# Edge-MLP stage: gather completion split into two half-group semaphores, with the waits of the pool and tensor queues rearranged

A Trainium2 kernel in raw Bass, reviewed for correctness before it was run.

## The reference

~~~python
import numpy as np
import jax
import jax.numpy as jnp
def _softmax(x, axis=-1):
    return jax.nn.softmax(x, axis=axis)
def _gelu(x):
    return jax.nn.gelu(x, approximate=True)
def _silu(x):
    return jax.nn.silu(x)
def _sigmoid(x):
    return jax.nn.sigmoid(x)
def _layernorm(x, axis=-1, eps=1e-05):
    m = jnp.mean(x, axis=axis, keepdims=True)
    v = jnp.var(x, axis=axis, keepdims=True)
    return (x - m) / jnp.sqrt(v + eps)
def _scatter_add(tgt, idx, src, axis=0):
    return tgt.at[idx].add(src)
def _segment_sum(src, seg, n):
    return jax.ops.segment_sum(src, seg, n)
kernel_name = 'mk_gnn_resnorm_d4_gnn_r8_edce85'
def setup_inputs(seed: int=0):
    np.random.seed(seed)
    _w = jnp.asarray
    def _rec_inputs():
        import jax
        import jax.numpy as jnp
        _gk = jax.random.key(seed)
        x = -0.0001006 + 1 * jax.random.normal(jax.random.fold_in(_gk, 1), (12500, 48), jnp.float32)
        src = jax.random.randint(jax.random.fold_in(_gk, 2), (200000,), 0, 12500, jnp.int32)
        dst = jax.random.randint(jax.random.fold_in(_gk, 3), (200000,), 0, 12500, jnp.int32)
        _o = jnp.argsort(dst, stable=True)
        src = src[_o]
        dst = dst[_o]
        edge_attr_16 = 0.000196303 + 1.00016 * jax.random.normal(jax.random.fold_in(_gk, 12), (200000, 16), jnp.float32)
        edge_weight = jax.random.uniform(jax.random.fold_in(_gk, 14), (200000,), jnp.float32, 0.0, 1)
        return (x, src, dst, edge_attr_16, edge_weight)
    x, src, dst, edge_attr_16, edge_weight = _rec_inputs()
    def _L0_gnn_setup():
        import jax, jax.numpy as jnp
        import numpy as np
        K = 10
        ALPHA = 0.1
        N_NODES = 12500
        N_EDGES = 200000
        D_FEAT = 48
        key = jax.random.key(seed)
        k1, k2, k3, k4 = jax.random.split(key, 4)
        feat = jax.random.normal(k1, (N_NODES, D_FEAT), dtype=jnp.float32)
        edge_weight = jax.random.uniform(k2, (N_EDGES,), dtype=jnp.float32)
        src = jax.random.randint(k3, (N_EDGES,), 0, N_NODES, dtype=jnp.int32)
        dst = jax.random.randint(k4, (N_EDGES,), 0, N_NODES, dtype=jnp.int32)
        return {'feat': feat, 'edge_weight': edge_weight, 'src': src, 'dst': dst}
    _L0_gnn_all = _L0_gnn_setup()
    _L0_gnn_in = {k: v for k, v in _L0_gnn_all.items() if k in ()}
    del _L0_gnn_all
    def _L1_gnn_setup():
        import jax, jax.numpy as jnp
        import numpy as np
        N_NODES = 12500
        N_EDGES = 200000
        N_FEAT = 48
        N_EDGE_FEAT = 16
        HIDDEN = 128
        key = jax.random.key(seed)
        ks = jax.random.split(key, 8)
        tot = 2 * N_FEAT + N_EDGE_FEAT
        s1 = 1.0 / np.sqrt(tot)
        s2 = 1.0 / np.sqrt(HIDDEN)
        return {'x': jax.random.normal(ks[0], (N_NODES, N_FEAT), dtype=jnp.float32), 'edge_index': jax.random.randint(ks[1], (2, N_EDGES), 0, N_NODES, dtype=jnp.int64), 'edge_feat': jax.random.normal(ks[2], (N_EDGES, N_EDGE_FEAT), dtype=jnp.float32), 'W1': jax.random.normal(ks[3], (tot, HIDDEN), dtype=jnp.float32) * s1, 'b1': jnp.zeros((HIDDEN,), dtype=jnp.float32), 'W2': jax.random.normal(ks[4], (HIDDEN, HIDDEN), dtype=jnp.float32) * s2, 'b2': jnp.zeros((HIDDEN,), dtype=jnp.float32), 'W3': jax.random.normal(ks[5], (HIDDEN, N_FEAT), dtype=jnp.float32) * s2, 'b3': jnp.zeros((N_FEAT,), dtype=jnp.float32)}
    _L1_gnn_all = _L1_gnn_setup()
    _L1_gnn_in = {k: v for k, v in _L1_gnn_all.items() if k in ('W1', 'b1', 'W2', 'b2', 'W3', 'b3')}
    del _L1_gnn_all
    def _L2_gnn_setup():
        import jax, jax.numpy as jnp
        import numpy as np
        N_NODES = 6250
        N_EDGES = 200000
        D_IN = 48
        D_OUT = 48
        key = jax.random.key(seed)
        k1, k2, k3, k4 = jax.random.split(key, 4)
        features = jax.random.normal(k1, (N_NODES, D_IN), dtype=jnp.float32)
        src = jax.random.randint(k2, (N_EDGES,), 0, N_NODES, dtype=jnp.int64)
        dst = jax.random.randint(k3, (N_EDGES,), 0, N_NODES, dtype=jnp.int64)
        std = np.sqrt(2.0 / (D_IN + D_OUT))
        W = jax.random.normal(k4, (D_OUT, D_IN), dtype=jnp.float32) * std
        b = jnp.zeros((D_OUT,), dtype=jnp.float32)
        return {'features': features, 'src': src, 'dst': dst, 'W': W, 'b': b}
    _L2_gnn_all = _L2_gnn_setup()
    _L2_gnn_in = {k: v for k, v in _L2_gnn_all.items() if k in ('W', 'b')}
    del _L2_gnn_all
    def _L3_gnn_setup():
        import jax, jax.numpy as jnp
        import numpy as np
        N_NODES = 12500
        N_EDGES = 200000
        IN_CH = 48
        OUT_CH = 48
        BN_EPS = 1e-05
        key = jax.random.key(seed)
        k1, k2, k3, k4 = jax.random.split(key, 4)
        x = jax.random.normal(k1, (N_NODES, IN_CH), dtype=jnp.float32)
        edge_index = jax.random.randint(k2, (2, N_EDGES), 0, N_NODES, dtype=jnp.int32)
        W = jax.random.normal(k3, (IN_CH, OUT_CH), dtype=jnp.float32) * (1.0 / np.sqrt(IN_CH))
        b = jnp.zeros((OUT_CH,), dtype=jnp.float32)
        gamma = jnp.ones((OUT_CH,), dtype=jnp.float32)
        beta = jnp.zeros((OUT_CH,), dtype=jnp.float32)
        return {'x': x, 'edge_index': edge_index, 'W': W, 'b': b, 'gamma': gamma, 'beta': beta}
    _L3_gnn_all = _L3_gnn_setup()
    _L3_gnn_in = {k: v for k, v in _L3_gnn_all.items() if k in ('W', 'b', 'gamma', 'beta')}
    del _L3_gnn_all
    return {'x': x, 'src': src, 'dst': dst, 'edge_attr_16': edge_attr_16, 'edge_weight': edge_weight, 'L1_gnn_W1': _L1_gnn_in['W1'], 'L1_gnn_b1': _L1_gnn_in['b1'], 'L1_gnn_W2': _L1_gnn_in['W2'], 'L1_gnn_b2': _L1_gnn_in['b2'], 'L1_gnn_W3': _L1_gnn_in['W3'], 'L1_gnn_b3': _L1_gnn_in['b3'], 'L2_gnn_W': _L2_gnn_in['W'], 'L2_gnn_b': _L2_gnn_in['b'], 'L3_gnn_W': _L3_gnn_in['W'], 'L3_gnn_b': _L3_gnn_in['b'], 'L3_gnn_gamma': _L3_gnn_in['gamma'], 'L3_gnn_beta': _L3_gnn_in['beta']}
def reference(x, src, dst, edge_attr_16, edge_weight, L1_gnn_W1, L1_gnn_b1, L1_gnn_W2, L1_gnn_b2, L1_gnn_W3, L1_gnn_b3, L2_gnn_W, L2_gnn_b, L3_gnn_W, L3_gnn_b, L3_gnn_gamma, L3_gnn_beta):
    import jax
    import jax.numpy as jnp
    def _L0_gnn_ref(feat, edge_weight, src, dst):
        import jax, jax.numpy as jnp
        import numpy as np
        K = 10
        ALPHA = 0.1
        N_NODES = 12500
        N_EDGES = 200000
        D_FEAT = 48
        n = feat.shape[0]
        feat_0 = feat
        def step(f, _):
            msg = f[src] * edge_weight[:, None]
            agg = jax.ops.segment_sum(msg, dst, num_segments=n)
            f = (1.0 - ALPHA) * agg + ALPHA * feat_0
            return (f, None)
        out, _ = jax.lax.scan(step, feat, None, length=K)
        return out
    def _L1_gnn_ref(x, edge_index, edge_feat, W1, b1, W2, b2, W3, b3):
        import jax, jax.numpy as jnp
        import numpy as np
        N_NODES = 12500
        N_EDGES = 200000
        N_FEAT = 48
        N_EDGE_FEAT = 16
        HIDDEN = 128
        source = edge_index[0]
        target = edge_index[1]
        edge = jnp.concatenate([x[source], x[target], edge_feat], axis=-1)
        h = jax.nn.relu(edge @ W1 + b1)
        h = jax.nn.relu(h @ W2 + b2)
        message = h @ W3 + b3
        n = x.shape[0]
        msum = jax.ops.segment_sum(message, target, num_segments=n)
        cnt = jax.ops.segment_sum(jnp.ones((target.shape[0],), dtype=x.dtype), target, num_segments=n)
        update = msum / jnp.maximum(cnt, 1.0)[:, None]
        return x + update
    def _L2_gnn_ref(features, src, dst, W, b):
        import jax, jax.numpy as jnp
        import numpy as np
        N_NODES = 6250
        N_EDGES = 200000
        D_IN = 48
        D_OUT = 48
        n = features.shape[0]
        ones = jnp.ones(src.shape[0], dtype=features.dtype)
        out_deg = jax.ops.segment_sum(ones, src, num_segments=n)
        in_deg = jax.ops.segment_sum(ones, dst, num_segments=n)
        ci = jax.lax.rsqrt(jnp.maximum(out_deg, 1.0))
        cj = jax.lax.rsqrt(jnp.maximum(in_deg, 1.0))
        msg = features[src] * ci[src][:, None]
        agg = jax.ops.segment_sum(msg, dst, num_segments=n) * cj[:, None]
        h = jnp.where(in_deg[:, None] > 0, agg, features)
        out = jax.nn.relu(h @ W.T + b)
        return out
    def _L3_gnn_ref(x, edge_index, W, b, gamma, beta):
        import jax, jax.numpy as jnp
        import numpy as np
        N_NODES = 12500
        N_EDGES = 200000
        IN_CH = 48
        OUT_CH = 48
        BN_EPS = 1e-05
        N = x.shape[0]
        loops = jnp.arange(N, dtype=edge_index.dtype)
        src = jnp.concatenate([edge_index[0], loops])
        dst = jnp.concatenate([edge_index[1], loops])
        deg = jax.ops.segment_sum(jnp.ones_like(dst, dtype=x.dtype), dst, num_segments=N)
        dinv = jax.lax.rsqrt(deg)
        norm = dinv[src] * dinv[dst]
        h = x @ W
        msg = h[src] * norm[:, None]
        agg = jax.ops.segment_sum(msg, dst, num_segments=N) + b
        mean = jnp.mean(agg, axis=0)
        var = jnp.mean(jnp.square(agg - mean), axis=0)
        y = (agg - mean) * jax.lax.rsqrt(var + BN_EPS) * gamma + beta
        return jax.nn.relu(y)
    edge_index = jnp.stack([src, dst])
    x = _layernorm(x + _L0_gnn_ref(x, edge_weight, src, dst), axis=-1)
    x = _layernorm(x + _L1_gnn_ref(x, edge_index, edge_attr_16, L1_gnn_W1, L1_gnn_b1, L1_gnn_W2, L1_gnn_b2, L1_gnn_W3, L1_gnn_b3), axis=-1)
    x = _layernorm(x + _L2_gnn_ref(x, src, dst, L2_gnn_W, L2_gnn_b), axis=-1)
    x = _layernorm(x + _L3_gnn_ref(x, edge_index, L3_gnn_W, L3_gnn_b, L3_gnn_gamma, L3_gnn_beta), axis=-1)
    return x
_drawn_inputs = setup_inputs
def setup_inputs(seed=0):
    import zlib
    import numpy as np
    out = dict(_drawn_inputs(seed))
    spreads = {'L1_gnn_b1': (0.0, 0.1),
     'L1_gnn_b2': (0.0, 0.1),
     'L1_gnn_b3': (0.0, 0.1),
     'L2_gnn_b': (0.0, 0.1),
     'L3_gnn_b': (0.0, 0.1),
     'L3_gnn_gamma': (1.0, 0.2),
     'L3_gnn_beta': (0.0, 0.1)}
    factors = {}
    for name, (base, spread) in spreads.items():
        noise = np.random.default_rng([zlib.crc32(name.encode()), seed]).standard_normal(out[name].shape)
        drawn = base * np.exp(spread * noise) if base else spread * noise
        out[name] = jnp.asarray(drawn.astype(out[name].dtype))
    for name, factor in factors.items():
        out[name] = (out[name] * factor).astype(out[name].dtype)
    return out
~~~

## The kernel before

This version passed the check below.

Parts that the change does not touch are left out, as marked.

~~~python
from contextlib import ExitStack
import concourse.bass as bass
from concourse import mybir
P = 128
TILES = 8
SLOTS = 4
GROUP = P * TILES
WIN = 2 * P
F32 = mybir.dt.float32
BF16 = mybir.dt.bfloat16
FP8 = mybir.dt.float8e4
I32 = mybir.dt.int32
ALU = mybir.AluOpType
ACT = mybir.ActivationFunctionType
AX = mybir.AxisListType.X
HOPS = 10
START = 4
HC2 = 64
ALPHA = 0.1
EPS = 1e-5
CAP = 32
QB4 = P // CAP
NSRC = (18, 16, 16, 16, 16, 16)
NTILE = (18, 16, 16, 16, 16, 17)
OVR = 1
def build(nc, x, src, dst, edge_attr, edge_weight, W1, b1, W2, b2, W3, b3, L2_W, L2_b,
          L3_W, L3_b, gamma, beta, out):
    N, D = x.shape
    E = src.shape[0]
    DE = edge_attr.shape[1]
    H = W2.shape[0]
    KS = D + DE
    NB = -(-N // P)
    NFULL = N // P
    NREST = N - NFULL * P
    GFULL = E // GROUP
    EREST = E - GFULL * GROUP
    TP = EREST // TILES
    NG = -(-E // GROUP)
    NG += -NG % SLOTS
    WINDOWS = -(-NB // 2)
    HALF = TILES // 2
    HC = H + 1
    assert EREST % TILES == 0 and sum(NSRC) == NB and NB % 7 == 0
    NGRP = -(-NB // QB4)
    NSB = NB + 1
    SLOTW = NGRP * NSB
    NBATCH = len(NSRC)
    FIRST_TILE = [sum(NTILE[:b]) for b in range(NBATCH)]
    G_COLS = [n * P // 4 for n in NSRC]
    BATCH_COLS = [g + n * P // 2 for g, n in zip(G_COLS, NTILE)]
    BATCH_AT = [sum(BATCH_COLS[:b]) for b in range(NBATCH)]
    ROW_COLS = sum(BATCH_COLS)
    KEYS = 2 * NB
    ctx = ExitStack()
    with ctx:
        def sb(name, shape, dt=F32):
            return ctx.enter_context(nc.sbuf_tensor(name, shape, dt))
        def pb(name, shape, dt=F32):
            return ctx.enter_context(nc.psum_tensor(name, shape, dt))
        sems_by_name = {}
        def sem(name):
            if name not in sems_by_name:
                sems_by_name[name] = ctx.enter_context(nc.semaphore(name))
            return sems_by_name[name]
        def stage():
            held, names = ExitStack(), {}
            def local(name):
                if name not in names:
                    names[name] = held.enter_context(nc.semaphore(name))
# ... lines 71 to 94 left out
        TMP_COLS = max(NB * D, 2 * 2 * HALF * P + 2 * HALF * P + HALF * (3 * H + 1) + 2 * P)
        A_TMP = (NB + 1) * HC
        A_HOT = A_TMP + TMP_COLS
        A_PARTS = A_HOT + SLOTS * TILES * WIN // 2
        A_MSG = A_PARTS + SLOTS * TILES * 3 * D // 2
        A_END = 30144
# ... lines 101 to 130 left out
        table = nc.dram_tensor("node_table", (NB * P, D), F32).ap()
        table_v = table.rearrange("(p b) f -> p b f", p=P)
        in_order = nc.dram_tensor("node_rows", ((NB + 1) * P, D), F32).ap()
        gs = nc.dram_tensor("onehots", (NGRP * P, ROW_COLS), F32).ap()
# ... lines 135 to 159 left out
        with nc.Block() as block:
# ... lines 161 to 173 left out
            LOADS = 32 if TP else 16
            XLOADS = 32 if NREST else 16
# ... lines 176 to 324 left out
        KW = P + 2
        CHUNKS = -(-NG * TILES // P)
# ... lines 327 to 344 left out
        key_rows = nc.dram_tensor("key_rows", (CHUNKS * P, P), BF16).ap()
# ... lines 346 to 352 left out
        with nc.Block() as block:
# ... lines 354 to 408 left out
            def _(sp):
                FULL_ROWS = NG * TILES // P
                LAST_ROWS = NG * TILES - FULL_ROWS * P
# ... lines 412 to 624 left out
        def aggregate_block(weighted):
            TG = SLOTS
# ... lines 627 to 631 left out
            with nc.Block() as block:
# ... lines 633 to 635 left out
                def _(act):
# ... lines 637 to 642 left out
                    with act.Fori(0, turns) as t:
                        for j in range(TG):
# ... lines 645 to 648 left out
                            else:
                                act.wait_ge(gathered[u], n * (16 * TILES) + 16 * TILES)
                            nc.scalar.copy(parts48[:, u, :, 0:D], msg[:, u, :, :]).then_inc(high, 1)
                            act.wait_ge(rest, l + 1)
                            nc.scalar.copy(parts48[:, u, :, D:2 * D], msg[:, u, :, :]).then_inc(middle, 1)
                @block.gpsimd
                def _(pool):
                    def claim(t, j):
                        l, u, n = at(t, j)
                        pool.wait_ge(idx_ready[u], n + 1)
                        pool.wait_ge(summed[u], n + 1)
                        pool.sem_inc(taken, 1)
                    def gather(u, k):
                        pool.indirect_dma_start(
                            out=msg[:, u, k, :], out_offset=None, in_=table,
                            in_offset=bass.IndirectOffsetOnAxis(ap=idx[:, u, k:k + 1], axis=0),
                        ).then_inc(gathered[u], 16)
                    with pool.Fori(0, turns) as t:
                        for j in range(TG):
# ... lines 668 to 671 left out
                def _(dve):
                    nc.vector.tensor_scalar(base[:, :], base0[:, :], sweep0[:, 0:1], None, ALU.add).then_inc(window, 1)
                    dve.wait_ge(window, 1)
                    nc.vector.tensor_scalar(base_blk[:, :], base[0:1, :], 1.0 / P, None, ALU.mult).then_inc(window, 1)
                    nc.vector.tensor_scalar(sweep0[:, :], sweep0[:, :], float(WIN), None, ALU.add).then_inc(window, 1)
                    dve.wait_ge(window, 3)
                    dve.wait_ge(window, 2)
                    def make_onehots(t, j):
                        l, u, n = at(t, j)
                        g = l
                        dve.wait_ge(summed[u], n + 1)
                        nc.vector.tensor_scalar(dloc[:, u, :], dst_f[:, bass.ds(g, 1), :].rearrange("p a k -> p (a k)"),
                                                base[:, bass.ds(g, 1)], None, ALU.subtract).then_inc(step, 1)
                        if weighted:
                            nc.vector.tensor_copy(wl[:, u, :], wgt[:, bass.ds(g, 1), :].rearrange("p a k -> p (a k)")).then_inc(step, 1)
                        dve.wait_ge(step, (l + 1) * nstep)
                        onehots(onehot_b[:, u, :, :], dloc[:, u, :]).then_inc(hot_ready[u], 1)
                    def add_sums(t, j):
                        l, u, n = at(t, j)
                        blk = dve.value_load(base_blk[0:1, bass.ds(l, 1)], min_val=0, max_val=NB - 1)
                        here = acc[:, bass.ds(blk * D, 2 * D)].rearrange("p (a f) -> p a f", a=2)
                        dve.wait_ge(summed[u], n + 2)
                        for c in range(3):
                            dve.wait_ge(added, l * 3 + (c + START))
                            nc.vector.tensor_tensor(here, here, ps[u % 2][:, :, c * D:(c + 1) * D], ALU.add).then_inc(added, 1)
                    make_onehots(0, 0)
                    with dve.Fori(0, turns) as t:
                        for j in range(TG):
                            l, u, n = at(t, j)
                            make_onehots(t, j + 1)
                            if weighted:
                                dve.wait_ge(gathered[u], n * (16 * TILES) + 16 * TILES)
                                nc.vector.tensor_tensor(msg[:, u, :, :], msg[:, u, :, :], wl[:, u, :].unsqueeze(2).broadcast_to([P, TILES, D]),
                                                        ALU.mult).then_inc(scaled, 1)
# ... lines 706 to 715 left out
                def _(pe):
# ... lines 717 to 719 left out
                    with pe.Fori(0, turns) as t:
                        for j in range(TG):
                            l, u, n = at(t, j)
                            pe.wait_ge(hot_ready[u], n + 1)
                            pe.wait_ge(parts_ready, l + 1)
                            pe.wait_ge(added, l * 3 + (START - 3))
                            for k in range(TILES):
                                for h in range(2):
                                    m = nc.tensor.matmul(ps[u % 2][:, h, 0:3 * D], onehot_b[:, u, k, h * P:(h + 1) * P], parts48[:, u, k, :],
                                                         start=k == 0, stop=k == TILES - 1)
                            m.then_inc(summed[u], 1)
            clear([*idx_ready, *hot_ready, *summed, step, window, taken, added, scaled, high, rest, middle, parts_ready], gathered)
        def aggregate_all(weighted):
# ... lines 733 to 790 left out
        def place_slots():
# ... lines 792 to 801 left out
            with nc.Block() as block:
                @block.scalar
                def _(act):
                    with act.Fori(0, NG // 2) as t:
                        for u in range(2):
                            g = t * 2 + u
                            act.wait_ge(summed, g + 1)
                            act.sem_inc(free_seen, 1)
                            nc.scalar.copy(value_now[:, u, :], slot_val[:, bass.ds(g, 1), HALF:TILES, :].rearrange("p a k v -> p (a k v)")).then_inc(value_picked, 1)
                            act.wait_ge(value_picked, g + 1)
                            act.sem_inc(free_seen, 1)
# ... lines 813 to 819 left out
                def _(dve):
# ... lines 821 to 824 left out
                    def make_values(g, u):
                        shape = [P, HALF, 2, 2 * CAP]
                        dve.wait_ge(row_hot, g + 1)
                        dve.wait_ge(summed, g + 1)
                        nc.vector.tensor_tensor(values[u][:, 0:HALF, :, :], by_row[u][:, :, 0:HALF].rearrange("p n k -> p k n").unsqueeze(2).broadcast_to(shape),
                                                slot_val[:, bass.ds(g, 1), 0:HALF, :].rearrange("p a k v -> p (a k) v").unsqueeze(3).broadcast_to(shape),
                                                ALU.mult).then_inc(valued, 1)
                    def make_tiles(g, u):
                        shape = [P, TILES, NSB]
                        dve.wait_ge(summed, g + 1)
                        nc.vector.tensor_tensor(by_tile[u], iota[:, 0:NSB].unsqueeze(1).broadcast_to(shape),
                                                src_tile[:, bass.ds(g, 1), :].rearrange("p a k -> p (a k)").unsqueeze(2).broadcast_to(shape),
                                                ALU.is_equal).then_inc(tile_hot, 1)
                    def add_slots(g, u):
                        blk = dve.value_load(base_blk[0:1, bass.ds(g, 1)], min_val=0, max_val=NB - 1)
                        here = slots[:, bass.ds(blk * NSB, NSB)]
                        dve.wait_ge(summed, g + 3)
                        dve.wait_ge(placed, g + 3)
                        nc.vector.tensor_tensor(here, here, banks[:, u, 0:NSB], ALU.add).then_inc(placed, 1)
# ... lines 844 to 868 left out
                def _(pe):
                    pe.sem_inc(summed, 2)
                    with pe.Fori(0, NG // 2) as t:
                        for u in range(2):
# ... lines 873 to 877 left out
                            for k in range(TILES):
                                m = nc.tensor.matmul(banks[:, u, 0:NSB], values[u][:, k, :, :].rearrange("p v n -> p (v n)"), by_tile[u][:, k, :],
                                                     start=k == 0, stop=k == TILES - 1)
                            m.then_inc(summed, 1)
            clear([prepared, valued_a, value_picked, free_seen, tile_hot, row_hot, valued, summed, placed])
            plane = [part(9900 + i * SLOTW, SLOTW) for i in range(4)]
# ... lines 884 to 952 left out
            ACT_B = NBATCH - 1
            ACT_TILES = slice(FIRST_TILE[ACT_B], FIRST_TILE[ACT_B] + NTILE[ACT_B])
# ... lines 955 to 1045 left out
        PW = 3 * D // 2
        x_rest = part(4800, 4800)
        next_rest = part(9600, 4800)
        MP_AT, RING_AT = 14400, 19776
        THIRDS = [range(i, i + NBATCH // 3) for i in range(0, NBATCH, NBATCH // 3)]
# ... lines 1051 to 1065 left out
        S_COLS = [n * P // 2 for n in NTILE]
        G_AT = [RING_AT + sum(G_COLS[:b]) for b in range(NBATCH)]
        S_AT = [RING_AT + sum(G_COLS) + sum(S_COLS[:b]) for b in range(NBATCH)]
# ... lines 1069 to 1071 left out
        SUM_PARTS = (slice(0, D), slice(D, 3 * D, 2), slice(D + 1, 3 * D, 2))
        X_AHEAD = NBATCH // 3
        LATE = NBATCH - 1
        EARLY_GROUPS = -(-FIRST_TILE[LATE] // QB4)
        LAST_TILE = (NGRP - 1) * QB4
        assert EARLY_GROUPS < NGRP - 3 and LAST_TILE > FIRST_TILE[LATE]
        def spmm(x_raw, frm, hops):
# ... lines 1079 to 1093 left out
            MOVES = NBATCH + 1
# ... lines 1095 to 1447 left out
        HQ = HALF * P
        HD = D + 1
        P3 = 3 * HD
        NPARTS = 4
        assert KS == HC2
        AT = SLOTS * TILES * KS
        HT = AT + SLOTS * TILES * DE
# ... lines 1455 to 1460 left out
            assert l1_at[0] <= A_END
            return part(l1_at[0] - n, n, dt)
        hot = l1_part(SLOTS * TILES * P // 2, BF16).rearrange("p (u k n) -> p u k n", u=SLOTS, k=TILES)
        hotT = l1_part(2 * HQ).rearrange("p (q e) -> p q e", q=2)
        rowsT = l1_part(2 * HQ).rearrange("p (q e) -> p q e", q=2)
        h1T = l1_part(2 * HQ).rearrange("p (q e) -> p q e", q=2)
        h2T = l1_part(4 * HQ).rearrange("p (q e) -> p q e", q=4)
        parts = l1_part(NPARTS * TILES * P3 // 2, BF16).rearrange("p (q k f) -> p q k f", q=NPARTS, k=TILES)
        rest = l1_part(2 * TILES * D).rearrange("p (q k f) -> p q k f", q=2, k=TILES)
        gsum = l1_part(HD)
        gsplit = l1_part(2 * HD).rearrange("p (a f) -> p a f", a=2)
        side = l1_part(2 * (NG + 1)).rearrange("p (g a) -> p g a", a=2)
        dst_rows = l1_part(SLOTS * GROUP).bitcast(I32).rearrange("p (u e) -> p u e", u=SLOTS)
        xwin = l1_part(SLOTS * D).rearrange("p (u f) -> p u f", u=SLOTS)
        keys = l1_part(NG * TILES).rearrange("p (g k) -> p g k", k=TILES)
        beyond = l1_part(NG * TILES).rearrange("p (g k) -> p g k", k=TILES)
        off_w = l1_part(NG * TILES).rearrange("p (g k) -> p g k", k=TILES)
        dst_mod = beyond.bitcast(I32)
        first_w = l1_part(NG + 1)
        row_w = l1_part(NG + 1)
        first_at = l1_part(NG + 1).bitcast(I32)
        psT2 = [banks[:, v, :] for v in range(2)]
        ps12 = [banks[:, 2 + v, :] for v in range(2)]
        ps22 = [banks[:, 4 + v, :] for v in range(2)]
        psM = banks[:, 6, 0:TILES * D].rearrange("p (k f) -> p k f", k=TILES)
        totals = banks[:, 7, 0:P3]
        L_LIN1, L_LIN2, L_MAP, L_HOT, L_SUM, L_DONE = 2, 4, 7, 8, 10, 11
        gathered, attr_in, dst_in, xwin_in, idx_ready = (slot_sems(f"l1_{n}") for n in ("gathered", "attr", "dst", "xwin", "idx"))
        (window, taken, dloc_ready, attr_placed, hotT_ready, hot_ready, transposed, rowsT_ready, lin1, h1T_ready, lin2, h2T_ready,
         mapped, hi_ready, rest_ready, mid_ready, lo_ready, summed, added, split_up, folded) = (
            sem(f"l1_{n}") for n in ("window", "taken", "dloc", "attr_placed", "hotT", "onehot", "transposed", "rowsT", "lin1", "h1T", "lin2",
                                     "h2T", "mapped", "hi", "rest", "mid", "lo", "summed", "added", "split", "folded"))
        NT = NG // SLOTS
        QT = 2 * SLOTS
        FREE = 2 * SLOTS
        HEAD = 2
        assert NT > HEAD + 2
        def when(eng, s, n):
            if not isinstance(n, int) or n > 0:
                eng.wait_ge(s, n)
        def live(q):
            return not isinstance(q, int) or 0 <= q < 2 * NG
        def half_steps(eng, step, looped, last):
            def turn(q0, g0, t0):
                for i in range(QT):
                    step(i, lambda lag: (q0(i - lag), g0((i - lag) // 2), t0((i - lag) // QT)))
            for tt in range(HEAD):
                turn(lambda n: tt * QT + n, lambda n: tt * SLOTS + n, lambda n: tt + n)
            with eng.Fori(0, looped) as t:
                turn(lambda n: t * QT + (HEAD * QT + n), lambda n: t * SLOTS + (HEAD * SLOTS + n), lambda n: t + (HEAD + n))
            for tt in range(looped + HEAD, NT):
                turn(lambda n: tt * QT + n, lambda n: tt * SLOTS + n, lambda n: tt + n)
            for i in range(last):
                step(i, lambda lag: (2 * NG + i - lag, NG + (i - lag) // 2, NT + (i - lag) // QT))
        with nc.Block() as block:
            @block.vector
            def _(dve):
                nc.vector.memset(sweep0[:, :], 0.0)
                nc.vector.memset(f01_raw[:, AT:HT], 0.0)
        with nc.Fori(0, sweeps1):
            with nc.Block() as block:
                @block.sync
                def _(sp):
                    def load_dst(g, u, p, free):
                        when(sp, hotT_ready, free)
                        sp.dma_start(dst_rows[:, u, 0:p * TILES],
                                     dst[bass.ds(g * GROUP, p * TILES)].rearrange("(a e) -> a e", a=1).broadcast_to([P, p * TILES])).then_inc(dst_in[u], 16)
                    def load_xwin(g, u, free):
                        at = sp.value_load(first_at[0:1, bass.ds(g, 1)], min_val=0, max_val=NB * P - 1)
                        when(sp, transposed, free)
                        sp.dma_start(xwin[:, u, :], in_order[bass.ds(at, P), :]).then_inc(xwin_in[u], 16)
                    def load_attr(g, u, p, free):
                        sp.wait_ge(attr_placed, free)
                        sp.dma_start(attr[0:p, u, :, :].rearrange("p k f -> p (k f)"),
                                     edge_attr[bass.ds(g * GROUP, p * TILES), :].rearrange("(p k) f -> p (k f)", k=TILES)).then_inc(attr_in[u], 16)
                    sp.wait_ge(window, 6)
                    for u in range(SLOTS):
                        load_dst(u, u, P, 0)
                        load_xwin(u, u, 0)
                        load_attr(u, u, P, u + 1)
                    with sp.Fori(0, NT - 2) as t:
                        for u in range(SLOTS):
                            g = t * SLOTS + (SLOTS + u)
                            load_dst(g, u, P, t * QT + (2 * u + 2))
                            load_xwin(g, u, t * QT + (2 * u + 2 + FREE))
                            load_attr(g, u, P, t * SLOTS + (SLOTS + u + 1))
                    for u in range(SLOTS):
                        g = (NT - 1) * SLOTS + u
                        at, p = (g, P) if g < GFULL else (g, TP) if g == GFULL and TP else (0, P if GFULL else TP)
                        load_dst(at, u, p, 2 * g - 6)
                        load_xwin(g, u, 2 * g - 6 + FREE)
                        load_attr(at, u, p, g + 1)
                @block.gpsimd
                def _(pool):
                    with pool.Fori(0, NT) as t:
                        for u in range(SLOTS):
                            pool.wait_ge(idx_ready[u], t + 1)
                            pool.wait_ge(transposed, t * QT + (2 * u + 2))
                            pool.sem_inc(taken, 1)
                            for k in range(TILES):
                                pool.indirect_dma_start(
                                    out=rows[:, u, k, 0:D], out_offset=None, in_=table,
                                    in_offset=bass.IndirectOffsetOnAxis(ap=idx[:, u, k:k + 1], axis=0),
                                ).then_inc(gathered[u], 16)
                @block.scalar
                def _(act):
                    def set_indices(g, u):
                        nc.scalar.copy(idx[:, u, :], src_i[:, bass.ds(g, 1), :].rearrange("p a k -> p (a k)")).then_inc(idx_ready[u], 1)
                    for u in range(SLOTS):
                        set_indices(u, u)
                    def step(i, at):
                        q3, g3, q2, g2, q1, (q, g, t) = at(L_MAP)[0], at(L_MAP)[1], at(L_LIN2)[0], at(L_LIN2)[1], at(L_LIN1)[0], at(0)
                        now, w, r = i % 2, (i - L_MAP) // 2 % NPARTS, (i - L_MAP) // 2 % 2
                        if live(q3) and now:
                            when(act, mapped, g3 + 1)
                            when(act, summed, g3 - (NPARTS - 1))
                            nc.scalar.copy(parts[:, w, :, 0:D], psM).then_inc(hi_ready, 1)
                        if live(q2):
                            when(act, lin2, q2 + 1)
                            when(act, mapped, g2 - 1)
                            nc.scalar.activation(h2T[:, i % 4, :], ps22[now], ACT.Relu, bias=b2_c[:, 0:1]).then_inc(h2T_ready, 1)
                        if live(q3) and now:
                            when(act, rest_ready, g3 + 1)
                            nc.scalar.copy(parts[:, w, :, HD:HD + D], rest[:, r, :, :]).then_inc(mid_ready, 1)
                        if live(q1):
                            when(act, lin1, q1 + 1)
                            when(act, lin2, q1 - 1)
                            nc.scalar.activation(h1T[:, now, :], ps12[now], ACT.Relu, bias=b1_c[:, 0:1]).then_inc(h1T_ready, 1)
                        if live(q):
                            when(act, transposed, q + (FREE + 1))
                            when(act, lin1, q - 1)
                            nc.scalar.copy(rowsT[:, now, :], psT2[now]).then_inc(rowsT_ready, 1)
                            if now:
                                set_indices(g + SLOTS, i // 2)
                    half_steps(act, step, NT - HEAD, L_MAP - 1)
                @block.vector
                def _(dve):
                    n = [0]
                    def link(ins):
                        n[0] += 1
                        ins.then_inc(window, 1)
                        dve.wait_ge(window, n[0])
                    link(nc.vector.memset(banks[:, 0:2, :], 0.0))
                    link(nc.vector.memset(parts[:, :, :, D:HD], 1.0))
# ... lines 1605 to 1624 left out
                    def turn_dst(q, g, t, u, j):
# ... lines 1626 to 1628 left out
                        nc.vector.tensor_scalar(hotT[:, j, :].rearrange("p (k e) -> p k e", k=HALF), mine,
                                                row_w[:, bass.ds(g, 1)], None, ALU.is_equal).then_inc(hotT_ready, 1)
                    def place_attr(q, g, t, u):
                        when(dve, attr_in[u], t * 16 + 16)
                        when(dve, transposed, q + 2)
                        nc.vector.tensor_copy(rows[:, u, :, D:KS], attr[:, u, :, :]).then_inc(attr_placed, 1)
                    def make_onehots(q, g, t, u):
                        when(dve, summed, g - (SLOTS - 1))
                        nc.vector.tensor_copy(dloc[:, u, :], keys[:, bass.ds(g, 1), :].rearrange("p a k -> p (a k)")).then_inc(dloc_ready, 1)
                        when(dve, dloc_ready, g + 1)
                        for k in range(TILES):
                            m = nc.vector.tensor_scalar(hot[:, u, k, :], iota_b[:, 0:P], dloc[:, u, k:k + 1], None, ALU.is_equal)
                        m.then_inc(hot_ready, 1)
                    def step(i, at):
                        (q3, g3, _), next_half, next_group, hot_group, done = at(L_MAP), at(-1), at(-2), at(L_HOT), at(L_DONE)
                        now, other, w, r = i % 2, (i + 1) % 2, (i - L_MAP) // 2 % NPARTS, (i - L_MAP) // 2 % 2
                        if live(q3) and now:
                            when(dve, hi_ready, g3 + 1)
                            when(dve, lo_ready, g3 - 1)
                            nc.vector.tensor_tensor(rest[:, r, :, :], psM, parts[:, w, :, 0:D], ALU.subtract).then_inc(rest_ready, 1)
                        if live(next_half[0]):
                            turn_dst(*next_half, (i + 1) // 2 % SLOTS, other)
# ... lines 1651 to 1654 left out
                        if live(q3) and now:
                            when(dve, mid_ready, g3 + 1)
                            nc.vector.tensor_tensor(parts[:, w, :, 2 * HD:2 * HD + D], rest[:, r, :, :], parts[:, w, :, HD:HD + D],
                                                    ALU.subtract).then_inc(lo_ready, 1)
                        if live(done[0]) and now:
                            q, g, t = done
                            when(dve, summed, g + 1)
                            when(dve, folded, g)
                            nc.vector.tensor_reduce(gsum, totals.rearrange("p (c f) -> p f c", c=3), AX, ALU.add).then_inc(added, 1)
                            blk = dve.value_load(base_blk[0:1, bass.ds(g, 1)], min_val=0, max_val=NB - 1)
                            here = acc[:, bass.ds(blk * HD, 2 * HD)].rearrange("p (a f) -> p a f", a=2)
                            when(dve, added, g + 1)
                            nc.vector.tensor_tensor(gsplit, gsum.unsqueeze(1).broadcast_to([P, 2, HD]),
                                                    side[:, bass.ds(g, 1), :].rearrange("p a c -> p (a c)").unsqueeze(2).broadcast_to([P, 2, HD]),
                                                    ALU.mult).then_inc(split_up, 1)
                            when(dve, split_up, g + 1)
                            nc.vector.tensor_tensor(here, here, gsplit, ALU.add).then_inc(folded, 1)
                    place_attr(0, 0, 0, 0)
                    turn_dst(0, 0, 0, 0, 0)
                    half_steps(dve, step, NT - HEAD - 1, L_DONE - 1)
                @block.tensor
                def _(pe):
                    pe.sem_inc(transposed, FREE)
                    def step(i, at):
                        (q4, g4, _), (q3, g3, _), q2, q1, (q, g, t) = at(L_SUM), at(L_MAP), at(L_LIN2)[0], at(L_LIN1)[0], at(0)
                        now = i % 2
                        if live(q3) and now:
                            when(pe, h2T_ready, q3 + 2)
                            when(pe, rest_ready, g3)
                            for k in range(TILES):
                                m = nc.tensor.matmul(psM[:, k, :], h2T[:, (i - L_MAP + k // HALF) % 4, k % HALF * P:(k % HALF + 1) * P], W3_s[:, :],
                                                     start=True, stop=True)
                            m.then_inc(mapped, 1)
                        if live(q2):
                            when(pe, h1T_ready, q2 + 1)
                            when(pe, h2T_ready, q2 - 1)
                            nc.tensor.matmul(ps22[now], W2_s[:, :], h1T[:, now, :], start=True, stop=True).then_inc(lin2, 1)
                        if live(q1):
                            when(pe, rowsT_ready, q1 + 1)
                            when(pe, h1T_ready, q1 - 1)
                            nc.tensor.matmul(ps12[now], W1_s[:, :], rowsT[:, now, :], start=True, stop=True).then_inc(lin1, 1)
                        if live(q):
                            u = i // 2
                            if not now:
                                pe.wait_ge(gathered[u], t * (16 * TILES) + 16 * TILES)
                                pe.wait_ge(xwin_in[u], t * 16 + 16)
                                pe.wait_ge(attr_placed, g + (SLOTS + 1))
                            pe.wait_ge(hotT_ready, q + 1)
                            when(pe, rowsT_ready, q - 1)
                            nc.tensor.matmul(psT2[now][HC2:HC2 + D, :], xwin[:, u, :], hotT[:, now, :], start=True, stop=True, skip_group_check=True)
                            for k in range(HALF):
                                m = nc.tensor.transpose(psT2[now][0:KS, k * P:(k + 1) * P], rows[:, u, HALF * now + k, :], ident[:, :])
                            m.then_inc(transposed, 1)
                        if live(q4) and not now:
                            when(pe, added, g4)
                            when(pe, hot_ready, g4 + 1)
                            when(pe, lo_ready, g4 + 1)
                            for k in range(TILES):
                                m = nc.tensor.matmul(totals, hot[:, (i - L_SUM) // 2 % SLOTS, k, :], parts[:, (i - L_SUM) // 2 % NPARTS, k, :],
                                                     start=k == 0, stop=k == TILES - 1)
                            m.then_inc(summed, 1)
                    half_steps(pe, step, NT - HEAD, L_SUM - 1)
            clear([*attr_in, *dst_in, *xwin_in, *idx_ready, window, taken, dloc_ready, attr_placed, hotT_ready, hot_ready, transposed, rowsT_ready,
                   lin1, h1T_ready, lin2, h2T_ready, mapped, hi_ready, rest_ready, mid_ready, lo_ready, summed, added, split_up, folded], gathered)
        wide = [P, NB, D]
        def steps(body):
            step, asked, rooted = sem("steps_step"), sem("steps_asked"), sem("steps_rooted")
            roots = []
            with nc.Block() as block:
                @block.vector
                def _(dve):
                    n = [0]
                    def link(ins):
                        n[0] += 1
                        ins.then_inc(step, 1)
                        dve.wait_ge(step, n[0])
                    def root(v):
                        roots.append((n[0], v))
                        dve.sem_inc(asked, 1)
                        dve.wait_ge(rooted, len(roots))
                        link(nc.vector.reciprocal(v, v))
                    body(link, root)
                @block.scalar
                def _(act):
                    for i, (at, v) in enumerate(roots):
                        act.wait_ge(asked, i + 1)
                        act.wait_ge(step, at)
                        nc.scalar.activation(v, v, ACT.Sqrt).then_inc(rooted, 1)
            clear([step, asked, rooted])
        acc1 = acc[:, 0:NB * HD].rearrange("p (b f) -> p b f", f=HD)
        c1 = sb("c1", [P, NB])
# ... lines 1746 to 1769 left out
        CB = 14
        NCH = NB // CB
        PAIRS = CB // 2
        assert NB % CB == 0 and NCH > 4
        JOBS = [(0, 0), (0, 1), (0, 2), (0, 3)]
# ... lines 1775 to 1778 left out
        JOB_AT = {j: i for i, j in enumerate(JOBS)}
        def between_sums():
# ... lines 1781 to 1797 left out
            with nc.Block() as block:
                @block.vector
                def _(dve):
# ... lines 1801 to 1812 left out
                    def centre(c):
                        i = JOB_AT[0, c]
                        dve.wait_ge(mapped, i + 1)
                        for h, (lo, hi) in enumerate(halves):
                            m = nc.vector.tensor_tensor(blocks(f01, c)[:, lo:hi, :], result(i, h), l2b_r[:, :].unsqueeze(1).broadcast_to([P, hi - lo, D]), ALU.add)
                            m.then_inc(taken, 1)
                        dve.wait_ge(taken, 2 * i + 2)
                        link(nc.vector.scalar_tensor_tensor(blocks(f01, c), blocks(f01, c), 0.0, blocks(xc, c), ALU.max, ALU.add))
                        link(nc.vector.tensor_reduce(node_cols(s1, c), blocks(f01, c), AX, ALU.add))
# ... lines 1822 to 1831 left out
                    def weigh_out(c):
                        i = JOB_AT[1, c]
                        dve.wait_ge(mapped, i + 1)
                        for h, (lo, hi) in enumerate(halves):
                            w = node_cols(c2, c)[:, lo:hi].unsqueeze(2).broadcast_to([P, hi - lo, D])
                            nc.vector.tensor_tensor(blocks(f01, c)[:, lo:hi, :], result(i, h), w, ALU.mult).then_inc(taken, 1)
                    link(nc.vector.tensor_scalar(c1[:, :], indeg[:, :], 1.0, None, ALU.max))
                    nc.vector.tensor_scalar(c2[:, :], indeg[:, :], 1.0, None, ALU.add).then_inc(asked, 1)
# ... lines 1840 to 1859 left out
                def _(act):
                    def keep(j):
                        i = JOB_AT[j]
                        act.wait_ge(turned, i + 1)
                        if i >= 2:
                            act.wait_ge(mapped, i - 1)
                        nc.scalar.copy(turnedT[i % 2][:, 0:4 * P], banks[0:2 * D, 2 * (i % 2), 0:4 * P])
                        nc.scalar.copy(turnedT[i % 2][:, 4 * P:PAIRS * P], banks[0:2 * D, 2 * (i % 2) + 1, 0:(PAIRS - 4) * P]).then_inc(kept, 1)
# ... lines 1868 to 1889 left out
                def _(pe):
# ... lines 1891 to 1901 left out
                    def map_pairs(i):
                        pe.wait_ge(kept, i + 1)
                        if i >= 2:
                            pe.wait_ge(taken, 2 * (i - 1))
                        for k in range(PAIRS):
                            m = nc.tensor.matmul(banks[:, 4 + 2 * (i % 2) + k // 4, k % 4 * 2 * D:(k % 4 + 1) * 2 * D], turnedT[i % 2][:, k * P:(k + 1) * P],
                                                 weights[JOBS[i][0]][:, :], start=True, stop=True)
                        m.then_inc(mapped, 1)
                    turn(0)
                    for i in range(len(JOBS)):
# ... lines 1912 to 1915 left out
                def _(pool):
                    for c in range(NCH):
                        pool.wait_ge(taken, 2 * JOB_AT[1, c] + 2)
                        nc.gpsimd.tensor_copy(blocks(accD, c), blocks(f01, c)).then_inc(again, 1)
                    pool.wait_ge(again, NCH)
                @block.sync
                def _(sp):
                    for c in range(NCH):
                        sp.wait_ge(taken, 2 * JOB_AT[1, c] + 2)
                        sp.dma_start(blocks(table_v, c), blocks(f01, c)).then_inc(tab, 16)
                    sp.wait_ge(tab, 16 * NCH)
# ... lines 1927 to 1968 left out
_INS = ["x", "src", "dst", "edge_attr_16", "edge_weight", "L1_gnn_W1", "L1_gnn_b1", "L1_gnn_W2", "L1_gnn_b2",
        "L1_gnn_W3", "L1_gnn_b3", "L2_gnn_W", "L2_gnn_b", "L3_gnn_W", "L3_gnn_b", "L3_gnn_gamma", "L3_gnn_beta"]
def kernel(**inputs):
# ... lines 1972 to 1977 left out
    for name in _INS:
        a = np.ascontiguousarray(inputs[name])
        arrays[f"in_{name}"] = a
        args.append(nc.dram_tensor(f"in_{name}", a.shape, mb.dt.from_np(a.dtype), kind="ExternalInput").ap())
    out = nc.dram_tensor("out", inputs["x"].shape, mb.dt.float32, kind="ExternalOutput").ap()
# ... lines 1983 to 1985 left out
~~~

## The change

The edge-MLP stage gathers eight tiles of source rows per group, and the tensor engine transposes them four at a time. The change gives each half of a slot its own completion semaphore, so the first four transposes can start before the last four gathers land. The destination-window matmul, which needs neither gathered rows nor edge attributes, moves ahead of those waits. The pool queue drops its direct wait on `transposed`, relying on `idx_ready` to say that a slot is free, and it waits for its own gathers before moving to the next slot.

~~~diff
--- before.py
+++ after.py
@@ -1484,12 +1484,13 @@
         ps22 = [banks[:, 4 + v, :] for v in range(2)]
         psM = banks[:, 6, 0:TILES * D].rearrange("p (k f) -> p k f", k=TILES)
         totals = banks[:, 7, 0:P3]
         L_LIN1, L_LIN2, L_MAP, L_HOT, L_SUM, L_DONE = 2, 4, 7, 8, 10, 11
-        gathered, attr_in, dst_in, xwin_in, idx_ready = (slot_sems(f"l1_{n}") for n in ("gathered", "attr", "dst", "xwin", "idx"))
-        (window, taken, dloc_ready, attr_placed, hotT_ready, hot_ready, transposed, rowsT_ready, lin1, h1T_ready, lin2, h2T_ready,
+        attr_in, dst_in, xwin_in, idx_ready = (slot_sems(f"l1_{n}") for n in ("attr", "dst", "xwin", "idx"))
+        gathered = [[sem(f"l1_gathered{u}_half{j}") for j in range(2)] for u in range(SLOTS)]
+        (window, taken, rows_seen, dloc_ready, attr_placed, hotT_ready, hot_ready, transposed, rowsT_ready, lin1, h1T_ready, lin2, h2T_ready,
          mapped, hi_ready, rest_ready, mid_ready, lo_ready, summed, added, split_up, folded) = (
-            sem(f"l1_{n}") for n in ("window", "taken", "dloc", "attr_placed", "hotT", "onehot", "transposed", "rowsT", "lin1", "h1T", "lin2",
+            sem(f"l1_{n}") for n in ("window", "taken", "rows_seen", "dloc", "attr_placed", "hotT", "onehot", "transposed", "rowsT", "lin1", "h1T", "lin2",
                                      "h2T", "mapped", "hi", "rest", "mid", "lo", "summed", "added", "split", "folded"))
         NT = NG // SLOTS
         QT = 2 * SLOTS
         FREE = 2 * SLOTS
@@ -1554,15 +1555,18 @@
                 def _(pool):
                     with pool.Fori(0, NT) as t:
                         for u in range(SLOTS):
                             pool.wait_ge(idx_ready[u], t + 1)
-                            pool.wait_ge(transposed, t * QT + (2 * u + 2))
                             pool.sem_inc(taken, 1)
                             for k in range(TILES):
                                 pool.indirect_dma_start(
                                     out=rows[:, u, k, 0:D], out_offset=None, in_=table,
                                     in_offset=bass.IndirectOffsetOnAxis(ap=idx[:, u, k:k + 1], axis=0),
-                                ).then_inc(gathered[u], 16)
+                                ).then_inc(gathered[u][k // HALF], 16)
+                            pool.wait_ge(gathered[u][0], t * (16 * HALF) + 16 * HALF)
+                            pool.sem_inc(taken, 1)
+                            pool.wait_ge(gathered[u][1], t * (16 * HALF) + 16 * HALF)
+                            pool.sem_inc(taken, 1)
                 @block.scalar
                 def _(act):
                     def set_indices(g, u):
                         nc.scalar.copy(idx[:, u, :], src_i[:, bass.ds(g, 1), :].rearrange("p a k -> p (a k)")).then_inc(idx_ready[u], 1)
@@ -1695,14 +1699,16 @@
                             nc.tensor.matmul(ps12[now], W1_s[:, :], rowsT[:, now, :], start=True, stop=True).then_inc(lin1, 1)
                         if live(q):
                             u = i // 2
                             if not now:
-                                pe.wait_ge(gathered[u], t * (16 * TILES) + 16 * TILES)
                                 pe.wait_ge(xwin_in[u], t * 16 + 16)
-                                pe.wait_ge(attr_placed, g + (SLOTS + 1))
                             pe.wait_ge(hotT_ready, q + 1)
                             when(pe, rowsT_ready, q - 1)
                             nc.tensor.matmul(psT2[now][HC2:HC2 + D, :], xwin[:, u, :], hotT[:, now, :], start=True, stop=True, skip_group_check=True)
+                            if not now:
+                                pe.wait_ge(attr_placed, g + (SLOTS + 1))
+                            pe.wait_ge(gathered[u][now], t * (16 * HALF) + 16 * HALF)
+                            pe.sem_inc(rows_seen, 1)
                             for k in range(HALF):
                                 m = nc.tensor.transpose(psT2[now][0:KS, k * P:(k + 1) * P], rows[:, u, HALF * now + k, :], ident[:, :])
                             m.then_inc(transposed, 1)
                         if live(q4) and not now:
@@ -1713,10 +1719,10 @@
                                 m = nc.tensor.matmul(totals, hot[:, (i - L_SUM) // 2 % SLOTS, k, :], parts[:, (i - L_SUM) // 2 % NPARTS, k, :],
                                                      start=k == 0, stop=k == TILES - 1)
                             m.then_inc(summed, 1)
                     half_steps(pe, step, NT - HEAD, L_SUM - 1)
-            clear([*attr_in, *dst_in, *xwin_in, *idx_ready, window, taken, dloc_ready, attr_placed, hotT_ready, hot_ready, transposed, rowsT_ready,
-                   lin1, h1T_ready, lin2, h2T_ready, mapped, hi_ready, rest_ready, mid_ready, lo_ready, summed, added, split_up, folded], gathered)
+            clear([*attr_in, *dst_in, *xwin_in, *idx_ready, window, taken, rows_seen, dloc_ready, attr_placed, hotT_ready, hot_ready, transposed, rowsT_ready,
+                   lin1, h1T_ready, lin2, h2T_ready, mapped, hi_ready, rest_ready, mid_ready, lo_ready, summed, added, split_up, folded], [s for pair in gathered for s in pair])
         wide = [P, NB, D]
         def steps(body):
             step, asked, rooted = sem("steps_step"), sem("steps_asked"), sem("steps_rooted")
             roots = []
~~~

## The check

The check is the build for the chip, then a run in the instruction-level simulator with its race detector on. The run must end, and the outputs must be finite and agree with the reference within bounds. The ways it can end:

A. it passes
B. a data race: two accesses to the same memory (SBUF, PSUM or DRAM) that nothing orders, a PSUM bank conflict among them
C. a semaphore race: a wait that different increments can meet, or an increment or clear that is not ordered with a wait and can change what the wait sees
D. deadlock or hang: instructions wait on each other for ever, whether the build finds the cycle, the simulator stops, or the run times out
E. NaN or inf turns up in an output or on the way
F. wrong values: finite, but they differ from the reference by more than the check allows
G. a read of memory that was never written or still holds another tile's data, or an access out of bounds
H. the build refuses the kernel: no space, an operand or instruction that the hardware rules do not allow, or a check of the builder such as low-precision accumulation
I. the chip stops the program with an error

## The review, before the run

**Reuse of `rows[:, u]` without the pool's wait on `transposed`.** This is the riskiest edit.
- The old wait for group g = 4t+u was `transposed >= 2g+2`. With the initial `FREE = 8`, that meant both halves of group g-4 were transposed.
- The remaining wait is `idx_ready[u] >= t+1`. For t ≥ 1, that increment comes from `set_indices(g + SLOTS, i // 2)`, issued when `now` is 1.
- It is issued after `when(act, transposed, q + (FREE + 1))`. With q = 2g'+1 the threshold is 2g'+10, so 2g'+2 transposes are done, which is both halves of g'.
- With g' = g-4 this is exactly the old condition. The scalar queue is in order, so the chain is transpose, scalar wait, index copy, pool wait.
- The first four `set_indices` calls carry no such wait, but nothing has used the slots in that sweep. The Block boundary and `clear` separate sweeps.

**Overwriting `idx[:, u, :]` under a gather.** The scalar engine rewrites it only after both halves are transposed. The PE waits on `gathered[u][0]` and `gathered[u][1]` before those transposes, so all eight gathers have finished.

**Gather counts.**
- `k // HALF` with HALF = 4 sends four DMAs of +16 to each semaphore, 64 per trip.
- Both waiters use `t * (16 * HALF) + 16 * HALF`, which is the full total, so no partial sum from several DMAs in flight can satisfy it. The Trainium skill's "DMA: Bandwidth & Descriptors" page warns about that case.
- Increments of trip t+1 cannot help a trip-t wait. The pool has waited for both halves itself. The PE's wait also precedes its transposes, which precede the `idx_ready` increment needed for the next gather.
- NG = 196 and NT = 49, so each semaphore ends at 3136, below the former 6272.

**PE order inside a half.**
- The matmul into `psT2[now][HC2:HC2 + D, :]` reads only `xwin` and `hotT`. It still follows `xwin_in`, `hotT_ready >= q+1` and `rowsT_ready >= q-1`.
- The last of these means the copy of q-2 out of that bank has ended. The scalar engine reads the bank for q only after `transposed`, so a stall between matmul and transposes exposes nothing.
- The initial `memset(banks[:, 0:2, :])` precedes `hotT_ready` on the vector queue through `link`, so moving the `attr_placed` wait does not uncover it.
- The matmul writes partitions 64–111 and the transposes write 0–63. These are different quadrants, and their order is unchanged.

**Attribute columns.** `attr_placed >= g + (SLOTS + 1)` is still waited in the even half before any transpose of the group. The odd half follows in PE order.

**Indices.** For live q, `u = i // 2` runs 0 to 3 and `now` matches the parity of q. Tail steps have q ≥ 2·NG and are not live, so they wait for no trip that never comes.

**Deadlock.** The pool's new waits depend only on DMAs already issued. The PE's waits only moved later, and no other queue gained one. The pool drains each slot before the next, which costs overlap but closes no cycle.

**Clear and naming.** The destination tuple and the name tuple both have 22 entries. `rows_seen` is in the clear list, and the nested `gathered` is flattened for the second argument. `taken` and `rows_seen` are never waited on.

**Numerics.** Operands and arithmetic are unchanged.

**Least trust.** The slot-reuse guarantee now passes through the scalar engine, so it deserves the least trust, though the numbers close. The remaining doubts lie in code left out: `clear` must accept eight entries instead of four, and five more long-lived semaphores must fit the 256 on the core, of which some are reserved.

Chances: A 88%, B 3%, C 3%, D 2%, E 0.5%, F 0.5%, G 0.5%, H 2%, I 0.5%.

Forecast: A

## The result

The version passed the check. It also gave the right result on a Trainium2 chip.

## Which parts matter

Each of these was run through the same check:

- the change without its part at lines 1705 to 1705 (from `for k in range(HALF):`) of the kernel before: failed with a data race ("RaceCondition: Single-core race (core 0) / READ(f01) without proper synchronization with prior op WRITE(f01) that updates l1_gathered0_half0 to 16, but this READ only waited on l1_gathered0_half0 >= 0 since its last clear or decrement (200 increments before that are not counted). The prior op is SDMA packets on SWDGE queue 0 (qPoolDynamic) engines 0,1,2,3,4,5,6,7,8,9,10,11,12,13,14,15 (#250 on engine 0). / Prior Instruction I-14216 :  PL DMACopy out=[dt.float32@f01_set:[[4800, 128], [1, 48]]] in=[dt.float32@node_table_set:[[48, 12544], [1, 48]], dt.int32")

## Why

**Gathered rows into the transposes.** The pool queue writes `rows[:, u, k, 0:D]` by DMA, and the tensor engine reads it in `nc.tensor.transpose(...)`. The order comes from one line on the tensor queue: `pe.wait_ge(gathered[u][now], t * (16 * HALF) + 16 * HALF)`.

With `HALF` = 4, `.then_inc(gathered[u][k // HALF], 16)` adds 64 to each half's semaphore per trip. The wait therefore asks for the whole count. The tile read, `HALF * now + k`, belongs to the half named by `gathered[u][now]`.

The run with a part left out decides this place. Without the lines inserted before `for k in range(HALF):`, the check failed with a data race. A read of `f01` had "only waited on l1_gathered0_half0 >= 0" and nothing ordered it after the gather's write. The same part also holds the `attr_placed` wait and the `rows_seen` increment. The report names only the gather semaphore, so the need for the other two lines is not shown.

**Why two semaphores per slot.** A single semaphore with a wait for 64 of 128 would have been a small and tempting slip. Completions from tiles 4–7 could have filled the count while a tile of the first half was still in flight. That variant was not run.

**Reuse of `rows` without the wait on `transposed`.** The pool's one remaining wait that says the slot is free is `idx_ready[u] >= t + 1`. After the first four, that increment comes from `set_indices(g + SLOTS, i // 2)` on the scalar queue. It follows `when(act, transposed, q + (FREE + 1))` with q = 2g + 1, so the threshold is 2g + 10.

`FREE` gives 8 in advance, so both halves of group g are transposed by then. For the next group in that slot, g + 4, the dropped wait asked for 2(g + 4) + 2 = 2g + 10, the same number. Calling `set_indices` in the even half would have asked only 2g + 9. The gather could then have overwritten tiles not yet transposed (not run).

**Reuse of `idx`.** The same scalar wait protects `idx[:, u, :]`. Both halves are transposed only after the tensor queue has seen both gather totals, so no gather is still reading the indices.

**Counts across trips.** The pool also waits for both totals of trip t before leaving the slot. Even without that, the next trip's gathers need an `idx_ready` that follows the transposes of this trip. Whether the detector needs the pool's extra waits, or the `taken` increments after them, is not settled; no run removed them. The `rows_seen` increment was removed only together with the tensor queue's waits.

**The matmul moved ahead of the waits.** It reads only `xwin` and `hotT` and keeps `xwin_in`, `hotT_ready` and `rowsT_ready` in front of it. The copy out of the bank still waits on `transposed`, which is incremented after the transposes.

**Attribute columns.** The `attr_placed` wait stands in the even half before any transpose of the group. The odd half follows on the same queue.

**Clearing.** The nested list is flattened by `[s for pair in gathered for s in pair]`, and `rows_seen` is in the first list. The body of `clear` is left out. The pass shows only that it accepts these arguments.

## On a chip

The version also gave the right result on a Trainium2 chip, so for these inputs no ordering fault showed in the result under real DMA timing. That gather waits must ask for full totals rests on the Trainium skill's "DMA: Bandwidth & Descriptors" page. Nothing shown says whether the split made the kernel faster, or how many chip runs were made.

## The review in hindsight

The forecast was right. The step it rested on most, which no run tested by removal, was the threshold sum: `set_indices` in the odd half waits for 2g' + 10, which is the condition the pool used to state directly. The second was the count of 64 per half against a wait for the full 64. The part left out confirms that the moved tensor-queue wait carries the ordering of gather against read, as the review assumed.

One place was thin. The review says that `taken` and `rows_seen` are never waited on, but does not ask why an increment is placed after each new wait. The evidence does not answer that either.

## What to carry to other kernels

When a direct wait is dropped in favour of an indirect one, write out the threshold that the remaining chain guarantees and compare it with the dropped one, in numbers. When DMAs that finish independently are to be consumed in parts, give each part its own semaphore and wait for that part's full total. When a wait is moved later in a queue, check that it still precedes the first instruction that reads or overwrites what it guards: here, leaving out the moved waits gave a data race.
